# A change to a kernel

A Trainium2 kernel in raw Bass. Each change is traced through the code before it is run; then its result is given, and at the end why.

## The inputs

From the reference program:

~~~python
kernel_name = 'mk_seq_preln_d2_jaxref_r8_de47d8'
~~~

The reference program's inputs, by name, type and shape:

~~~text
L0_attn_x: float32 [32, 256, 128]
L0_attn_Wa: float32 [128, 128]
L0_attn_Wx: float32 [128, 128]
L0_attn_ba: float32 [128]
L0_attn_bx: float32 [128]
L0_attn_Lam: float32 [128]
L0_ffn_router_w: float32 [128, 14]
L0_ffn_w1: float32 [14, 128, 256]
L0_ffn_b1: float32 [14, 256]
L0_ffn_w2: float32 [14, 256, 128]
L0_ffn_b2: float32 [14, 128]
L1_attn_in_proj_w: float32 [800, 128]
L1_attn_conv_w: float32 [512, 1, 4]
L1_attn_conv_b: float32 [512]
L1_attn_dt_bias: float32 [32]
L1_attn_A_log: float32 [32]
L1_attn_D: float32 [32]
L1_attn_norm_w: float32 [256]
L1_attn_out_proj_w: float32 [128, 256]
L1_ffn_norm_scale: float32 [128]
L1_ffn_gate_w: float32 [128, 8]
L1_ffn_gate_b: float32 [8]
L1_ffn_mlp1_w: float32 [8, 128, 512]
L1_ffn_mlp1_b: float32 [8, 512]
L1_ffn_mlp2_w: float32 [8, 256, 128]
L1_ffn_mlp2_b: float32 [8, 128]
~~~

## The kernel

This version passes the check below. Parts that the changes do not touch are left out, as marked.

~~~python
from contextlib import ExitStack
import concourse.bass as bass
from concourse import mybir
F32 = mybir.dt.float32
BF16 = mybir.dt.bfloat16
I32 = mybir.dt.int32
ALU = mybir.AluOpType
ACT = mybir.ActivationFunctionType
AX = mybir.AxisListType
P = 128
D = 128
SEQ = 256
NB = 32
NT = NB * SEQ // P
# ... lines 15 to 17 left out
E1, F1, H1 = 8, 512, 256
NJ0 = -(-(NT + E0) // 4) * 4
NJ1 = -(-(2 * NT + E1) // 4) * 4
NH, HD, ST, DI = 32, 8, 128, 256
Q = 64
NC = SEQ // Q
# ... lines 24 to 63 left out
def setup(nc, m, d):
    with ExitStack() as ctx:
# ... lines 66 to 74 left out
        def _(e):
# ... lines 76 to 80 left out
            dm(m.Gw[:], d.L1_ffn_gate_w)
# ... lines 82 to 85 left out
            dm(m.hv[0:NH, 0:1], col(d.L1_attn_dt_bias))
            dm(m.hv[0:NH, 1:2], col(d.L1_attn_A_log))
# ... lines 88 to 92 left out
            dm(m.Dh[:], d.L1_attn_D.rearrange("(o h) -> o h", o=1).broadcast_to([P, NH]))
            dm(m.gb[:], d.L1_ffn_gate_b.rearrange("(o h) -> o h", o=1).broadcast_to([P, E1]))
# ... lines 95 to 102 left out
        def _(e):
# ... lines 104 to 116 left out
            for b in range(2):
                c(e.memset(m.rh[:, b, :], 0.0))
                for r in range(3):
                    v = m.rh[32 * r:32 * r + 32, b, :].rearrange("p (h l) -> p h l", l=Q)
                    c(e.affine_select(out=v, in_=v, compare_op=ALU.not_equal, fill=-1.0, base=0,
                                      pattern=[[-1, NH], [0, Q]], channel_multiplier=1))
# ... lines 123 to 148 left out
        def _(e):
# ... lines 150 to 155 left out
            c(e.activation(m.hv[0:NH, 2:3], m.hv[0:NH, 1:2], ACT.Exp))
            c(e.mul(m.hv[0:NH, 3:4], m.hv[0:NH, 2:3], -1.0))
# ... lines 158 to 167 left out
        def _(e):
# ... lines 169 to 171 left out
            for k in range(7):
                n = 32 if k == 6 else P
                c(e.tensor_copy(m.WinT[:, k * 128:k * 128 + n], pT[:, k // 4, (k % 4) * 128:(k % 4) * 128 + n]))
# ... lines 175 to 177 left out
            c(e.tensor_scalar(m.Gw[:], m.Gw[:], m.vec[:, 3:4], None, ALU.mult))
def rglru(nc, m, d):
    W = TPS * P
    with ExitStack() as ctx:
# ... lines 182 to 185 left out
        xnT, hT = sb("xnT", [P, 4, W]), sb("hT", [P, 2, W])
# ... lines 187 to 192 left out
        (s_mva, s_xn, s_xT, s_xnT, s_gates, s_tr, s_ti, s_ex, s_at, s_sq, s_rt, s_gi, s_y, s_yT, s_x1, s_mvb, s_hn,
         s_hT, s_hTs, s_log, s_lgd, s_hst0, s_hst1, c_st, c_rs, c_rs2, c_bt) = (sem(n) for n in
            ("mva", "xn", "xT", "xnT", "gates", "tr", "ti", "ex", "at", "sq", "rt", "gi", "y", "yT", "x1", "mvb",
             "hn", "hT", "hTs", "log", "lgd", "hst0", "hst1", "cst", "crs", "crs2", "cbt"))
# ... lines 197 to 200 left out
        def _(e):
            def pre(j, b, q):
# ... lines 203 to 205 left out
                for t in range(TPS):
                    e.bn_stats(sta[:, b, t, :], m.X[:, bass.ds(j * TPS + t, 1), :].rearrange("p c d -> p (c d)")).then_inc(c_st, 1)
# ... lines 208 to 211 left out
            def norm(j, b, mv, rs, out, chain, done):
                e.wait_ge(chain, j * 2 + 2)
                for t in range(TPS):
                    e.tensor_scalar(out[:, b, t, :], m.X[:, bass.ds(j * TPS + t, 1), :].rearrange("p c d -> p (c d)"),
# ... lines 216 to 225 left out
            def decay(j, b, q):
                e.wait_ge(s_ex, j + 1)
                e.tensor_scalar(at[:, b, :], ex[:, b, :], m.vec[:, 4:5], 1.0, ALU.mult, ALU.min).then_inc(s_at, 1)
                e.wait_ge(s_at, j + 1)
                e.tensor_tensor(sq[:, b, :], at[:, b, :], at[:, b, :], ALU.mult).then_inc(s_sq, 1)
                e.wait_ge(s_ti, j + 1)
                e.scalar_tensor_tensor(out=gi[:, b, :], in0=ti[:, b, :], scalar=1.0, in1=xnT[:, b, :],
                                       op0=ALU.add, op1=ALU.mult).then_inc(s_gi, 1)
            def scan(j, b, q):
# ... lines 235 to 238 left out
                for g in range(2):
                    v = slice(g * SEQ, (g + 1) * SEQ)
                    ins = e.tensor_tensor_scan(yf[:, b, v], at[:, b, v], bt[:, b, v], 0.0, ALU.mult, ALU.add)
                ins.then_inc(s_y, 1)
            def post(j, b, q):
                e.wait_ge(s_yT, j + 1)
                x = m.X[:, bass.ds(j * TPS, TPS), :].rearrange("p c d -> p (c d)")
# ... lines 246 to 248 left out
                for t in range(TPS):
                    e.bn_stats(stb[:, b, t, :], m.X[:, bass.ds(j * TPS + t, 1), :].rearrange("p c d -> p (c d)")).then_inc(c_rs2, 1)
# ... lines 251 to 254 left out
            def logits(j, b, q):
                e.wait_ge(s_log, j + 1)
                e.tensor_copy(m.lg0[:, bass.ds(j * TPS, TPS), :],
                              pL[:, 0:TPS * E0].rearrange("p (t k) -> p t k", k=E0)).then_inc(s_lgd, 1)
            pipeline(e, NS1, [(3, post), (2, scan), (0, pre), (1, decay), (3, post_norm), (0, pre_norm), (4, logits)])
# ... lines 260 to 273 left out
        def _(e):
            for b in range(2):
                e.dma_start(m.junk[0:1, b:b + 1], d.x[0:1, b:b + 1]).then_inc(s_hst[b], 16)
            def store(j, b, q):
                e.wait_ge(s_hn, j * TPS + TPS)
                e.dma_start(m.h0[bass.ds(j * W, W), :].rearrange("(c p) f -> p c f", p=P), hn[:, b]).then_inc(s_hst[b], 16)
# ... lines 280 to 283 left out
        def _(e):
# ... lines 285 to 312 left out
            def logits(j, b, q):
# ... lines 314 to 316 left out
                for t in range(TPS):
                    ins = e.matmul(pL[:, t * E0:(t + 1) * E0], hT[:, b, t * P:(t + 1) * P], m.Wr[:], start=True, stop=True)
# ... lines 319 to 321 left out
        def _(e):
# ... lines 323 to 327 left out
            def tanhs(j, b, q):
                e.wait_ge(s_gates, j + 1)
                e.activation(tr[:, b, :], pR[:], ACT.Tanh, bias=m.vec[:, 5:6], scale=0.5).then_inc(s_tr, 1)
                e.activation(ti[:, b, :], pI[:], ACT.Tanh, bias=m.vec[:, 6:7], scale=0.5).then_inc(s_ti, 1)
                e.wait_ge(s_tr, j + 1)
                e.activation(ex[:, b, :], tr[:, b, :], ACT.Exp, bias=m.cst[:, 0:1], scale=-0.5 * LN8).then_inc(s_ex, 1)
            def root(j, b, q):
                e.wait_ge(s_sq, j + 1)
                e.activation(rt[:, b, :], sq[:, b, :], ACT.Sqrt, bias=m.cst[:, 1:2], scale=-0.25).then_inc(s_rt, 1)
            def ht(j, b, q):
                e.wait_ge(s_hT, j + 1)
                e.copy(hT[:, b, :], pH[:]).then_inc(s_hTs, 1)
            pipeline(e, NS1, [(2, root), (1, tanhs), (4, ht), (0, xnt)])
def route(nc, m, d, layer):
    E, K, NJ = ((E0, 1, NJ0), (E1, 2, NJ1))[layer]
    lg = (m.lg0, m.lg1)[layer]
    with ExitStack() as ctx:
# ... lines 345 to 365 left out
        lgv = lg[:].rearrange("p t k -> p k t")
# ... lines 367 to 369 left out
        def _(e):
# ... lines 371 to 438 left out
            for k in range(K):
                base = k * NT
                def match(j, b, q, k=k, base=base):
                    if not (k == 0 and isinstance(j, int) and j < 2):
                        e.wait_ge(s_used, j + (base - 1))
                    lan = lanef[:, k, bass.ds(j, 1)]
                    tl = tilf[:, k, bass.ds(j, 1)]
                    e.tensor_scalar(mb[:, b, :], m.ioc[:, 0:P], lan, None, ALU.is_equal).then_inc(s_m, 1)
                    e.tensor_scalar(ma[:, b, :], m.ioc[:, 0:NJ], tl, m.idp1[:, bass.ds(j, 1)],
# ... lines 448 to 482 left out
def experts(nc, m, d, layer):
    E, NJ, F = ((E0, NJ0, F0), (E1, NJ1, F1))[layer]
# ... lines 485 to 488 left out
    with ExitStack() as ctx:
# ... lines 490 to 492 left out
        ix, xs, xT = sb("ix", 1, I32), sb("xs", D), sb("xT", D)
        hb, hh, hT = sb("hb", F), sb("hh", 256), sb("hT", 256)
# ... lines 495 to 497 left out
        s_xTp, s_xT, s_h, s_hb, s_hh, s_hTp, s_hT, s_y, s_yo, s_gm, s_sg, s_ln, s_gl, s_ix = (
            sem(n) for n in ("xTp", "xT", "h", "hb", "hh", "hTp", "hT", "y", "yo", "gm", "sg", "ln", "gl", "ix"))
# ... lines 500 to 503 left out
        def expert_registers(e):
            regs = [e.alloc_register(f"expert{layer}_{i}") for i in range(2 * R)]
            def load(turn):
                e.load(regs, ex[0:1, bass.ds(turn * R, 2 * R)])
# ... lines 508 to 512 left out
        def _(e):
            def index(j, b, q):
# ... lines 515 to 517 left out
                e.tensor_copy(ix[:, b, :], src[:, bass.ds(j, 1)]).then_inc(s_ix, 1)
            def gather(j, b, q):
# ... lines 520 to 523 left out
                e.indirect_dma_start(xs[:, b, :], None, hd, bass.IndirectOffsetOnAxis(ap=ix[:, b, :], axis=0)).then_inc(s_gat[b], 16)
# ... lines 525 to 532 left out
        def _(e):
            load_experts, expert = expert_registers(e)
            def turn_x(j, b, q):
# ... lines 536 to 538 left out
                e.transpose(pX[:, b % 2, 0:P], xs[:, b, :], m.ident[:]).then_inc(s_xTp, 1)
            def up(j, b, q):
# ... lines 541 to 544 left out
                e.matmul(pH[:, b % 2, 0:F], xT[:, b, :], w1[:, bass.ds(r, 1), :].rearrange("p o f -> p (o f)"), start=True, stop=True).then_inc(s_h, 1)
# ... lines 546 to 552 left out
            def down(j, b, q):
# ... lines 554 to 557 left out
                for c in range(2):
                    ins = e.matmul(pY[:, b % 2, 0:P], hT[:, b, c * P:(c + 1) * P],
                                   w2[:, bass.ds(r * 2 + c, 1), :].rearrange("p o f -> p (o f)"), start=c == 0, stop=c == 1)
# ... lines 561 to 563 left out
        def _(e):
# ... lines 565 to 569 left out
            def act(j, b, q):
# ... lines 571 to 575 left out
                else:
# ... lines 577 to 579 left out
                    e.activation(sg[:, b, :], g[:, b, :], ACT.Sigmoid, scale=1.702).then_inc(s_sg, 1)
            def ht(j, b, q):
# ... lines 582 to 584 left out
                e.copy(hT[:, b, :], pT[:, b % 2, 0:256]).then_inc(s_hT, 1)
            pipeline(e, NJ, [(7, ht), (3, xt), (5, act)], R)
        @block.vector
        def _(e):
            load_experts, expert = expert_registers(e)
            def bias1(j, b, q):
# ... lines 591 to 595 left out
                e.tensor_tensor(hb[:, b, :], pH[:, b % 2, 0:F], b1[:, bass.ds(r, 1), :].rearrange("p o f -> p (o f)"), ALU.add).then_inc(s_hb, 1)
            def clip(j, b, q):
                hv = hb[:, b, :].rearrange("p (f two) -> p f two", two=2)
# ... lines 599 to 601 left out
                e.tensor_scalar(g[:, b, :], hv[:, :, 0], 7.0, None, ALU.min).then_inc(s_gm, 1)
                e.tensor_scalar(ln[:, b, :], hv[:, :, 1], 7.0, -7.0, ALU.min, ALU.max).then_inc(s_ln, 1)
# ... lines 604 to 608 left out
            def bias2(j, b, q):
# ... lines 610 to 613 left out
                e.tensor_tensor(yo[:, b, :], pY[:, b % 2, 0:P], b2[:, bass.ds(r, 1), :].rearrange("p o f -> p (o f)"), ALU.add).then_inc(s_yo, 1)
            pipeline(e, NJ, [(DOWN, bias2)] + [(5, glu)] * layer + [(UP, bias1)] + [(UP, clip)] * layer, R, load_experts)
        @block.sync
        def _(e):
            def store(j, b, q):
                e.wait_ge(s_yo, j + 1)
                e.dma_start(ys[bass.ds(j * P, P), :], yo[:, b, :]).then_inc(s_sto[b], 16)
# ... lines 621 to 623 left out
def mamba(nc, m, d):
    with ExitStack() as ctx:
        sb = lambda n, s, t=F32: ctx.enter_context(nc.sbuf_tensor("m_" + n, s, t))
        sem = lambda n: m.sem("m_" + n)
        yg, un, uT = sb("yg", [P, 2, 2, D]), sb("un", [P, 2, 2, D]), sb("uT", [P, 2, SEQ])
        sta, mva, rsa = sb("sta", [P, 2, 2, 6]), sb("mva", [P, 2, 2, 2]), sb("rsa", [P, 2, 2, 2])
        stc, mvc, rsc = sb("stc", [P, 2, 2, 6]), sb("mvc", [P, 2, 2, 2]), sb("rsc", [P, 2, 6, 2])
        acc, xc = sb("acc", [P, 4, SEQ]), sb("xc", [P, 4, SEQ])
        dtr, dab, dln, dmx = (sb(n, [NH, SEQ]) for n in ("dtr", "dab", "dln", "dmx"))
        dt, dA, acs = sb("dt", [NH, 2, SEQ]), sb("dA", [NH, SEQ]), sb("acs", [NH, 2, SEQ])
        nr, r2 = sb("nr", [NH, SEQ]), sb("r2", [NH, 2 * Q])
        p1, p2, pm = sb("p1", [NH, SEQ]), sb("p2", [NH, SEQ]), sb("pm", [NH, SEQ], BF16)
        ew, dtt = sb("ew", [P, 2, 2, 4, NH]), sb("dtt", [P, 2, 2, NH])
        xs, xd, sz = (sb(n, [P, 2, 2, DI]) for n in ("xs", "xd", "sz"))
        xdt = sb("xdt", [P, 2, DI])
        cbs, cbm = sb("cbs", [P, 2, 384]), sb("cbm", [P, 2, 2, Q])
        x1, x23, x3b = sb("x1", [Q, 2, DI]), sb("x23", [P, 2, 2, DI]), sb("x3b", [Q, 2, DI])
        E, M = sb("E", [P, 2, 512]), sb("M", [P, 4, 512])
        t1, y, gt, gT = sb("t1", [P, 2, DI]), sb("y", [P, 2, DI]), sb("gt", [P, 2, 2, DI]), sb("gT", [P, 512])
        ss, rr = sb("ss", [P, 2, 2]), sb("rr", [P, 2, 2, 2])
        h1, hT = sb("h1", [P, 2, 2, D]), sb("hT", [P, SEQ])
        done_with = m.lg0[:].rearrange("p t k -> p (t k)")
        v = done_with[:, 0:4 * D].rearrange("p (b t f) -> p b t f", b=2, t=2)
        sqj = done_with[:, 4 * D:4 * D + DI]
        bank = [ctx.enter_context(nc.psum_tensor(f"m_b{k}", [P, 512], F32)) for k in range(4)]
        pArg = ctx.enter_context(nc.psum_tensor("m_arg", [P, 2, 512], F32))
        pD = ctx.enter_context(nc.psum_tensor("m_D", [P, 2, 512], F32))
        k = {n: sem(n) for n in (
            "x2", "mva", "cst", "rs", "un", "uT_p", "uT", "conv_p", "dt_p", "z_p", "xp", "acc0", "acc", "xc", "sz",
            "dtr", "dtc", "sp", "dtv", "hmv", "hm", "acs", "p", "q", "lp", "rows", "argd", "arg", "E", "M", "D", "O",
            "t1", "xd0", "xd", "Y", "gt", "ss", "rr", "gT_p", "gT", "out", "x3", "mvc", "cst3", "rs3", "v", "h1",
            "hT_p", "hT", "gate", "lg", "x4", "hm_p", "ew", "xT_p", "cb_p", "xs", "cbs", "xdt", "xm", "xoff", "x23",
# ... lines 656 to 671 stand in the diff
                i = place - back
                other, name = uses[i % len(uses)]
                jj = j + (lag - other) + i // len(uses)
                if isinstance(j, int):
                    if jj < 0:
                        if i // len(uses) < -8:
                            return
                        continue
                    if jj >= NB:
                        continue
                e.wait_ge(k[name], jj + 1)
                return
        def tiles(j, n=2):
            return m.X[:, bass.ds(j * 2, n), :]
        row = lambda a: a.rearrange("p c d -> p (c d)")
        @block.sync
        def _(e):
            e.dma_start(m.w1b, d.L1_ffn_mlp1_w.rearrange("e p f -> p e f")).then_inc(k["w"], 16)
            e.dma_start(m.b1b, d.L1_ffn_mlp1_b.rearrange("(o e) f -> o e f", o=1).broadcast_to([P, E1, F1])).then_inc(k["w"], 16)
            e.dma_start(m.w2b, d.L1_ffn_mlp2_w.rearrange("e (c p) f -> p (e c) f", p=P)).then_inc(k["w"], 16)
            e.dma_start(m.b2b, d.L1_ffn_mlp2_b.rearrange("(o e) f -> o e f", o=1).broadcast_to([P, E1, D])).then_inc(k["w"], 16)
# ... lines 693 to 701 left out
                    for c in range(2):
                        o = t * 128 + c * Q
                        e.dma_start(m.rh[96 + 3 * c:99 + 3 * c, t, :].rearrange("r (h l) -> r h l", l=Q),
                                    m.lp[0:96, b, o:o + Q]).then_inc(k[f"rows{t}"], 16)
                return piece
            def store(j, b, q):
                e.wait_ge(k["h1"], j * 2 + 2)
                e.dma_start(m.h1d[bass.ds(j * SEQ, SEQ), :].rearrange("(c p) f -> p c f", p=P), h1[:, b]).then_inc(s_st[b], 16)
            pipeline(e, NB, timeline([(43.5, store), (21.5, rows(0)), (24.5, rows(1))]))
            e.wait_ge(k["w"], 64)
            for b in range(2):
                e.wait_ge(s_st[b], 16 * (NB // 2 + 1))
        @block.tensor
# ... lines 715 to 725 stand in the diff
                    ins.then_inc(k["conv_p"], 1)
# ... lines 727 to 733 stand in the diff
            def exponents(u):
                def piece(j, b, q):
                    t = u // 4
                    if u % 4 == 0:
                        e.wait_ge(k[f"rows{t}"], j * 32 + 32)
                    if not (early(j, 1) and u < 2):
                        e.wait_ge(k["E"], j * 8 + (u - 1))
                    e.matmul(pArg[:, u % 2, :], m.lp[0:102, b, t * P:(t + 1) * P],
                             m.rh[0:102, t, (u % 4) * 512:(u % 4 + 1) * 512], start=True, stop=True).then_inc(k["arg"], 1)
                return piece
            def diagonal(u):
                def piece(j, b, q):
                    t = u // 4
                    e.wait_ge(k["M"], j * 8 + (u + 1))
                    if u == 0:
                        e.wait_ge(k["xm"], j * 2 + 2)
                    if u % 4 == 0 and not early(j, 1):
                        e.wait_ge(k["Y"], j * 8 + 4 * (t - 1))
                    for i in range(4):
                        hp = (u % 4) * 4 + i
                        ins = e.matmul(pD[:, t, hp * 32:hp * 32 + 32], M[:, u % 4, i * P:(i + 1) * P],
                                       m.xm[:, b, t, hp * 32:hp * 32 + 32], start=True, stop=True)
                    ins.then_inc(k["D"], 1)
                return piece
            def off_diagonal(j, b, q):
# ... lines 759 to 765 stand in the diff
                e.matmul(O[0:Q, DI:2 * DI], cbs[:, b, P:P + Q], x23[:, b, 0, :], start=True, stop=True)
                e.matmul(O[Q:P, DI:2 * DI], cbs[:, b, P + Q:2 * P], x23[:, b, 1, :], start=True, stop=False, skip_group_check=True)
                e.matmul(O[Q:P, DI:2 * DI], cbs[0:Q, b, 2 * P + Q:3 * P], x3b[:, b, :], start=False, stop=True,
                         skip_group_check=True).then_inc(k["O"], 1)
# ... lines 770 to 807 stand in the diff
                                       m.WoT[:, c, :], start=c == 0, stop=c == 1)
# ... lines 809 to 830 stand in the diff
            e.preload_act_table_set("natural_log_exp_and_others")
            def softplus(j, b, q):
                e.wait_ge(k["dt_p"], j + 1)
                if not early(j, 1):
                    e.wait_ge(k["sp"], j)
                e.activation(dtr[:], bank[3][0:NH, 0:SEQ], ACT.Identity, bias=m.hv[0:NH, 0:1], scale=1.0).then_inc(k["dtr"], 1)
                e.wait_ge(k["dtr"], j + 1)
                e.activation(dab[:], dtr[:], ACT.Abs).then_inc(k["dtc"], 1)
                e.wait_ge(k["dtc"], j * 3 + 1)
                e.activation(dab[:], dab[:], ACT.Exp, scale=-1.0).then_inc(k["dtc"], 1)
                e.wait_ge(k["dtc"], j * 3 + 2)
                if not early(j, 1):
                    e.wait_ge(k["dtv"], j)
                e.activation(dln[:], dab[:], ACT.Ln, bias=m.cst[0:NH, 2:3], scale=1.0).then_inc(k["dtc"], 1)
            def conv_input(h):
                def piece(j, b, q):
                    if not early(j, 2):
                        e.wait_ge(k["acc"], j * 4 - 4)
                    if not early(j, 1):
                        e.wait_ge(k["xc"], j)
                    e.wait_ge(k["conv_p"], j * 2 + (h + 1))
                    e.copy(m.xp[:, b, 2 * h:2 * h + 2, 3:3 + SEQ], bank[h][:].rearrange("p (c l) -> p c l", c=2)).then_inc(k["xp"], 1)
                    for c in range(2):
                        ch = 2 * h + c
                        ins = e.activation(acc[:, ch, :], bank[h][:, c * SEQ:(c + 1) * SEQ], ACT.Identity,
                                           bias=m.cb[:, ch:ch + 1], scale=m.cw[:, ch, 3:4])
                    ins.then_inc(k[("acc0a", "acc0")[h]], 1)
                return piece
            def part0(j, b, q):
# ... lines 860 to 865 left out
            def part1(j, b, q):
# ... lines 867 to 870 left out
            def part2(j, b, q):
# ... lines 872 to 875 left out
            def keep_uT(j, b, q):
# ... lines 877 to 879 left out
                e.copy(uT[:, b, :], bank[0][:, 0:SEQ]).then_inc(k["uT"], 1)
            def decay(u):
                def piece(j, b, q):
                    e.wait_ge(k["arg"], j * 8 + (u + 1))
                    if not (early(j, 1) and u < 2):
                        e.wait_ge(k["M"], j * 8 + (u - 1))
                    e.activation(E[:, u % 2, :], pArg[:, u % 2, :], ACT.Exp).then_inc(k["E"], 1)
                return piece
            def boundary_decays(j, b, q):
                e.wait_ge(k["hm_p"], j + 1)
                if not early(j, 2):
                    e.wait_ge(k["t1"], j - 1)
# ... lines 892 to 894 left out
                e.activation(ew[:, b].rearrange("p t k h -> p (t k h)"), bank[0][:, 0:2 * P], ACT.Exp)
                e.copy(dtt[:, b].rearrange("p t h -> p (t h)"), bank[0][:, 2 * P:2 * P + 2 * NH]).then_inc(k["ew"], 1)
            def silu(j, b, q):
# ... lines 898 to 904 left out
                e.activation(sz[:, b].rearrange("p t f -> p (t f)"), bank[2][:], ACT.Silu).then_inc(k["sz"], 1)
                e.preload_act_table_set("natural_log_exp_and_others")
            def keep_x(j, b, q):
# ... lines 908 to 911 left out
                e.copy(xs[:, b].rearrange("p t f -> p (t f)"), bank[1][:]).then_inc(k["xs"], 1)
            def keep_bc(j, b, q):
# ... lines 914 to 917 left out
                e.copy(cbs[:, b, :], bank[2][:, 0:384]).then_inc(k["cbs"], 1)
            def spread_x(j, b, q):
# ... lines 920 to 925 left out
            def square_sum(t):
                def piece(j, b, q):
                    e.wait_ge(k["gt"], j * 2 + (t + 1))
                    if not early(j, 2):
                        e.wait_ge(k["rr"], j * 2 - 2)
                    if not (early(j, 1) and t == 0):
                        e.wait_ge(k["ss"], j * 2 + t)
                    e.activation(sqj, gt[:, b, t, :], ACT.Square, accum_out=ss[:, b, t:t + 1]).then_inc(k["ss"], 1)
                return piece
            def keep_gT(j, b, q):
                e.wait_ge(k["gT_p"], j + 1)
                if not early(j, 1):
                    e.wait_ge(k["out"], j)
                e.copy(gT[:], bank[1][:]).then_inc(k["gT"], 1)
            def scale_h(j, b, q):
                e.wait_ge(k["rs3"], j * 6 + 6)
                e.wait_ge(k["v"], j * 2 + 2)
                e.wait_ge(s_st[b], q * 16 + 16)
                if not early(j, 2):
                    e.wait_ge(k["hT_p"], j - 1)
                for t in range(2):
                    e.mul(h1[:, b, t, :], v[:, b, t, :], rsc[:, b, 5, t:t + 1]).then_inc(k["h1"], 1)
            def keep_hT(j, b, q):
                e.wait_ge(k["hT_p"], j + 1)
                if not early(j, 1):
# ... lines 951 to 961 stand in the diff
                if not early(j, 2):
                    e.wait_ge(k["hm_p"], j - 1)
                    e.wait_ge(k["q"], j * 2 - 2)
                e.wait_ge(k["dtr"], j + 1)
                e.tensor_scalar(dmx[:], dtr[:], 0.0, None, ALU.max).then_inc(k["sp"], 1)
                e.wait_ge(k["sp"], j + 1)
                e.wait_ge(k["dtc"], j * 3 + 3)
                e.tensor_tensor(dt[:, b, :], dmx[:], dln[:], ALU.add).then_inc(k["dtv"], 1)
                e.wait_ge(k["dtv"], j + 1)
                e.tensor_scalar(dA[:], dt[:, b, :], m.hv[0:NH, 3:4], None, ALU.mult).then_inc(k["dA"], 1)
                e.wait_ge(k["dA"], j + 1)
                e.tensor_tensor_scan(acs[:, b, :], m.rst[0:NH, :], dA[:], 0.0, ALU.mult, ALU.add).then_inc(k["acs"], 1)
            def boundary_sums(j, b, q):
# ... lines 975 to 978 left out
                c(e.tensor_tensor(nr[:].rearrange("h (c l) -> h c l", l=Q), a[:, :, Q - 1:Q].broadcast_to([NH, NC, Q]), a, ALU.subtract))
# ... lines 980 to 987 left out
            def taps(*steps):
                def piece(j, b, q):
                    for h, tap in steps:
                        for ch in (2 * h, 2 * h + 1):
                            if tap == 0:
                                e.wait_ge(k["xp"], j * 2 + (h + 1))
                                e.wait_ge(k[("acc0a", "acc0")[h]], j + 1)
                            else:
                                e.wait_ge(k["cst"], j * 8 + (4 * h + 2 * (tap - 1) + ch % 2 + 1))
                            ins = e.scalar_tensor_tensor(out=acc[:, ch, :], in0=m.xp[:, b, ch, tap:tap + SEQ],
                                                         scalar=m.cw[:, ch, tap:tap + 1], in1=acc[:, ch, :],
                                                         op0=ALU.mult, op1=ALU.add)
                            ins.then_inc(k["cst"] if tap < 2 else k["acc"], 1)
                return piece
            def add_expert(j, b, q):
                e.wait_ge(k["yg"], j * 32 + 32)
                for t in range(2):
                    x = m.X[:, bass.ds(j * 2 + t, 1), :].rearrange("p c d -> p (c d)")
                    e.scalar_tensor_tensor(out=x, in0=yg[:, b, t, :], scalar=m.wt0[:, bass.ds(j * 2 + t, 1)], in1=x,
# ... lines 1007 to 1011 left out
                for t in range(2):
                    e.bn_stats(sta[:, b, t, :], m.X[:, bass.ds(j * 2 + t, 1), :].rearrange("p c d -> p (c d)")).then_inc(k["mva"], 1)
# ... lines 1014 to 1017 left out
            def norm_u(j, b, q):
# ... lines 1019 to 1021 left out
                for t in range(2):
                    e.tensor_scalar(un[:, b, t, :], m.X[:, bass.ds(j * 2 + t, 1), :].rearrange("p c d -> p (c d)"),
                                    mva[:, b, t, 0:1], rsa[:, b, 1, t:t + 1], ALU.subtract, ALU.mult).then_inc(k["un"], 1)
            def masked(u):
                def piece(j, b, q):
                    e.wait_ge(k["E"], j * 8 + (u + 1))
                    if u == 0:
                        e.wait_ge(k["cbm"], j * 4 + 4)
                    if not (early(j, 1) and u < 4):
                        e.wait_ge(k["D"], j * 8 + (u - 3))
                    e.scalar_tensor_tensor(out=M[:, u % 4, :].rearrange("p (h l) -> p h l", l=Q),
                                           in0=E[:, u % 2, :].rearrange("p (h l) -> p h l", l=Q), scalar=1.0,
                                           in1=cbm[:, b, u // 4, :].unsqueeze(1).broadcast_to([P, 8, Q]),
                                           op0=ALU.min, op1=ALU.mult).then_inc(k["M"], 1)
                return piece
            def far(j, b, q):
# ... lines 1038 to 1040 left out
                dec = lambda p0, p1_, t: ew[p0:p1_, b, t, 0, :].unsqueeze(2).broadcast_to([p1_ - p0, NH, HD])
                hv = lambda a: a.rearrange("p (h e) -> p h e", e=HD)
                e.tensor_tensor(hv(t1[Q:P, 0, :]), hv(bank[2][Q:P, 0:DI]), dec(Q, P, 0), ALU.mult)
                e.tensor_tensor(hv(t1[:, 1, :]), hv(bank[2][:, DI:2 * DI]), dec(0, P, 1), ALU.mult).then_inc(k["t1"], 1)
            def own(t):
                def piece(j, b, q):
                    e.wait_ge(k["D"], j * 8 + 4 * (t + 1))
                    e.wait_ge(k["xd"], j * 2 + (t + 1))
                    if not early(j, 1):
                        e.wait_ge(k["gt"], j * 2 + (t - 1))
                    for a in range(2):
                        for c in range(2):
                            o = y[c * Q:(c + 1) * Q, t].rearrange("p (h a e) -> p h a e", a=2, e=HD)[:, :, a, :]
                            i1 = xd[c * Q:(c + 1) * Q, b, t].rearrange("p (h a e) -> p h a e", a=2, e=HD)[:, :, a, :]
                            i0 = pD[a * Q:(a + 1) * Q, t].rearrange("p (h a c e) -> p h a c e", a=2, c=2, e=HD)[:, :, a, c, :]
                            e.tensor_tensor(o, i0, i1, ALU.add).then_inc(k["Y"], 1)
                return piece
            def times_dt(j, b, q):
                e.wait_ge(k["xs"], j + 1)
                e.wait_ge(k["ew"], j + 1)
# ... lines 1061 to 1063 left out
                e.tensor_tensor(xdt[:].rearrange("p t (h e) -> p (t h) e", e=HD), xs[:, b].rearrange("p t (h e) -> p (t h) e", e=HD),
                                dtt[:, b].rearrange("p t h -> p (t h)").unsqueeze(2).broadcast_to([P, 2 * NH, HD]), ALU.mult).then_inc(k["xdt"], 1)
            def times_decays(j, b, q):
# ... lines 1067 to 1069 left out
                e.tensor_tensor(x23[:, b].rearrange("p i (h e) -> p i h e", e=HD),
                                xdt[:, 0, :].rearrange("p (h e) -> p h e", e=HD).unsqueeze(1).broadcast_to([P, 2, NH, HD]),
                                ew[:, b, 0, 2:4, :].unsqueeze(3).broadcast_to([P, 2, NH, HD]), ALU.mult).then_inc(k["x23"], 1)
            def residual(j, b, q):
                e.wait_ge(k["out"], j + 1)
                e.wait_ge(k["rr"], j * 2 + 2)
                for t in range(2):
                    x = m.X[:, bass.ds(j * 2 + t, 1), :].rearrange("p c d -> p (c d)")
                    ins = e.scalar_tensor_tensor(out=x, in0=bank[3][:, t * P:(t + 1) * P], scalar=rr[:, b, 1, t:t + 1], in1=x,
                                                 op0=ALU.mult, op1=ALU.add)
                ins.then_inc(k["x3"], 1)
                e.wait_ge(k["x3"], j + 1)
# ... lines 1082 to 1084 left out
                for t in range(2):
                    e.bn_stats(stc[:, b, t, :], m.X[:, bass.ds(j * 2 + t, 1), :].rearrange("p c d -> p (c d)")).then_inc(k["mvc"], 1)
                e.wait_ge(k["mvc"], j * 4 + 2)
                alone(e, m)
                for t in range(2):
                    e.bn_aggr(mvc[:, b, t, :], stc[:, b, t, :]).then_inc(k["mvc"], 1)
            def normalise(j, b, q):
                e.wait_ge(k["rs3"], j * 6 + 6)
                if not early(j, 2):
                    e.wait_ge(k["h1"], j * 2 - 2)
                for t in range(2):
                    e.tensor_scalar(v[:, b, t, :], m.X[:, bass.ds(j * 2 + t, 1), :].rearrange("p c d -> p (c d)"),
                                    mvc[:, b, t, 0:1], rsc[:, b, 1, t:t + 1], ALU.subtract, ALU.mult).then_inc(k["v"], 1)
                e.wait_ge(k["v"], j * 2 + 2)
                x = tiles(j)
# ... lines 1100 to 1113 stand in the diff
        def _(e):
            def fetch(j, b, q):
                if not early(j, 1):
                    e.wait_ge(k["yg"], j * 32)
                alone(e, m)
                e.tensor_copy(m.idx[:, 0:2], m.pos0[:, bass.ds(j * 2, 2)]).then_inc(k["idx"], 1)
                e.wait_ge(k["idx"], j + 1)
                if not early(j, 2):
                    e.wait_ge(k["x2"], j * 2 - 2)
                alone(e, m)
                for t in range(2):
                    e.indirect_dma_start(yg[:, b, t, :], None, m.y0, bass.IndirectOffsetOnAxis(ap=m.idx[:, t:t + 1], axis=0)).then_inc(k["yg"], 16)
            def rstd_u(j, b, q):
                e.wait_ge(k["mva"], j * 4 + 4)
# ... lines 1128 to 1133 left out
            def rest1(j, b, q):
                e.wait_ge(k["p"], j * 3 + 1)
                e.tensor_tensor(p1[:], acs[:, b, :], m.lp[0:32, b, :], ALU.subtract).then_inc(k["q"], 1)
            def rest2(j, b, q):
# ... lines 1138 to 1140 left out
            def times_D(j, b, q):
                e.wait_ge(k["xs"], j + 1)
                if not early(j, 2):
                    e.wait_ge(k["Y"], j * 8 - 8)
                hv = lambda a: a.rearrange("p t (h e) -> p t h e", e=HD)
                e.tensor_tensor(hv(xd[:, b]), hv(xs[:, b]), m.Dh[:].unsqueeze(1).unsqueeze(3).broadcast_to([P, 2, NH, HD]), ALU.mult).then_inc(k["xd0"], 1)
            def add_far(j, b, q):
                e.wait_ge(k["t1"], j + 1)
                e.wait_ge(k["xd0"], j + 1)
                fetched(j)
                e.tensor_tensor(xd[Q:P, b, 0, :], xd[Q:P, b, 0, :], t1[Q:P, 0, :], ALU.add).then_inc(k["xd"], 1)
                e.wait_ge(k["xd"], j * 2 + 1)
                e.tensor_tensor(xd[:, b, 1, :], xd[:, b, 1, :], t1[:, 1, :], ALU.add).then_inc(k["xd"], 1)
            def gated(t):
                def piece(j, b, q):
                    e.wait_ge(k["Y"], j * 8 + 4 * (t + 1))
                    e.wait_ge(k["sz"], j + 1)
                    if not early(j, 2):
                        e.wait_ge(k["gT_p"], j - 1)
                        e.wait_ge(k["ss"], j * 2 - 2)
                    e.tensor_tensor(gt[:, b, t], y[:, t], sz[:, b, t], ALU.mult).then_inc(k["gt"], 1)
                return piece
            def chunk_decays(j, b, q):
# ... lines 1164 to 1167 left out
                w = lambda t, i: ew[0:Q, b, t, i, :].unsqueeze(2).broadcast_to([Q, NH, HD])
# ... lines 1169 to 1172 left out
            def causal_bc(j, b, q):
                e.wait_ge(k["cbs"], j + 1)
# ... lines 1175 to 1177 left out
                for t in range(2):
                    for g in range(2):
                        r = slice(g * Q, (g + 1) * Q)
                        e.tensor_tensor(cbm[r, b, t, :], cbs[r, b, t * 2 * P + g * Q:t * 2 * P + (g + 1) * Q], m.causal[r, :], ALU.mult).then_inc(k["cbm"], 1)
                        e.wait_ge(k["cbm"], j * 4 + (t * 2 + g + 1))
            def rstd_gated(j, b, q):
                e.wait_ge(k["ss"], j * 2 + 2)
                if not early(j, 2):
                    e.wait_ge(k["x3"], j - 1)
# ... lines 1187 to 1189 left out
                c(e.tensor_tensor(rr[:, b, 1, :], rr[:, b, 0, :], m.mhalf[:, 0:2], ALU.pow))
            def rstd_h(j, b, q):
                e.wait_ge(k["mvc"], j * 4 + 4)
                if not early(j, 2):
                    e.wait_ge(k["h1"], j * 2 - 2)
                alone(e, m)
                c = Chain(e, k["rs3"], 6, j, m)
                var = mvc[:, b, :, 1]
                r = lambda i: rsc[:, b, i, :]
                c(e.tensor_scalar(r(0), var, EPS, None, ALU.add))
                c(e.tensor_tensor(r(1), r(0), m.mhalf[:, 0:2], ALU.pow))
                c(e.tensor_tensor(r(2), r(1), r(1), ALU.mult))
                c(e.tensor_tensor(r(3), r(2), var, ALU.mult))
# ... lines 1203 to 1210 stand in the diff
        ix = ctx.enter_context(nc.sbuf_tensor("c_ix", [P, 4, 2], I32))
        sem = lambda n: m.sem("c_" + n)
        s_ix, s_a, s_x, s_out = (sem(n) for n in ("ix", "a", "x", "out"))
        s_g = [sem(f"g{i}") for i in range(4)]
        block = ctx.enter_context(nc.Block())
        @block.gpsimd
        def _(e):
            def gather(q, b, first):
                if not first:
                    e.wait_ge(s_x, q * 4 + (b - 3))
                alone(e, m)
                t = q * 4 + b
                e.tensor_copy(ix[:, b, :], m.pos1[:, :, bass.ds(t, 1)].rearrange("p k o -> p (k o)")).then_inc(s_ix, 1)
                e.wait_ge(s_ix, t + 1)
                alone(e, m)
                for i in range(2):
                    e.indirect_dma_start(yg[:, b, i, :], None, m.y1, bass.IndirectOffsetOnAxis(ap=ix[:, b, i:i + 1], axis=0)).then_inc(s_g[b], 16)
# ... lines 1228 to 1233 left out
        def _(e):
            with e.Fori(0, NT // 4, 1) as q:
                for b in range(4):
                    t = q * 4 + b
                    x = m.X[:, bass.ds(t, 1), :].rearrange("p c d -> p (c d)")
                    e.wait_ge(s_g[b], q * 32 + 32)
                    for i, s in ((0, s_a), (1, s_x)):
                        e.scalar_tensor_tensor(out=x, in0=yg[:, b, i, :], scalar=m.wt1[:, i, bass.ds(t, 1)], in1=x,
# ... lines 1242 to 1245 left out
        def _(e):
            with e.Fori(0, NT // 4, 1) as q:
                e.wait_ge(s_x, q * 4 + 4)
                e.dma_start(out[bass.ds(q * 4 * P, 4 * P), :].rearrange("(c p) f -> p c f", p=P),
                            m.X[:, bass.ds(q * 4, 4), :]).then_inc(s_out, 16)
# ... lines 1251 to 1253 left out
def build(nc, d, out):
    m = Memory()
    with ExitStack() as ctx:
# ... lines 1257 to 1271 left out
        m.Wr, m.Gw, m.gb = sb("Wr", [P, E0]), sb("Gw", [P, E1]), sb("gb", [P, E1])
        m.vec = sb("vec", [P, 8])
        m.hv = sb("hv", [P, 4])
        m.cw, m.cb, m.Dh = sb("cw", [P, 4, 4]), sb("cb", [P, 4]), sb("Dh", [P, NH])
        m.WinT, m.WoT = sb("WinT", [P, 800]), sb("WoT", [P, 2, D])
        m.ident, m.ones = sb("ident", [P, P]), sb("ones", [P, P])
        m.onesb, m.before = sb("onesb", [P, P], BF16), sb("before", [P, P], BF16)
        m.causal, m.ioc = sb("causal", [P, Q]), sb("ioc", [P, NJ1])
        m.idp1, m.mhalf, m.cst = sb("idp1", [P, NT]), sb("mhalf", [P, 4]), sb("cst", [P, 4])
        m.rst = sb("rst", [P, SEQ])
        m.rh, m.lp = sb("rh", [P, 2, 2048], BF16), sb("lp", [P, 2, SEQ], BF16)
        m.hm, m.xm, m.xp = sb("hm", [P, 2, SEQ]), sb("xm", [P, 2, 2, 512]), sb("xp", [P, 2, 4, 3 + SEQ])
        m.junk, m.junka, m.junkv = sb("junk", [P, 8]), sb("junka", [P, 1]), sb("junkv", [P, 1])
        m.lg0, m.lg1 = sb("lg0", [P, NT, E0]), sb("lg1", [P, NT, E1])
# ... lines 1286 to 1293 left out
        m.w1b, m.b1b, m.w2b, m.b2b = cut(0, E1, F1), cut(4096, E1, F1), cut(8192, 2 * E1, D), cut(10240, E1, D)
# ... lines 1295 to 1306 left out
def kernel(**inputs):
# ... lines 1308 to 1312 left out
    for name, value in inputs.items():
        a = np.ascontiguousarray(value)
        if name == "L0_attn_x":
            a = a.reshape(NB * SEQ, D)
# ... lines 1317 to 1319 left out
    out = nc.dram_tensor("out_dram", (NB * SEQ, D), F32, kind="ExternalOutput").ap()
    build(nc, d, out)
    r = run(nc, [arrays], core_ids=[0])
    return r.results[0]["out_dram"].reshape(NB, SEQ, D)
~~~

## The check

Each version is built for the chip and then run in the instruction-level simulator with its race detector on. The run must end, and the outputs must be finite and agree with the reference within bounds. A version can fail by a data race, a semaphore race, a deadlock, NaN or inf, wrong values, a read of memory that it has not written, or a refusal by the build. The simulator fills memory that was never written with NaN and refuses most reads of bytes that still belong to an earlier tile.

## Change 1, to the kernel above

~~~diff
--- before.py
+++ after.py
@@ -656,16 +656,17 @@
             "cbm", "idx", "yg", "dA", "rows0", "rows1", "w")}
         s_st = [sem("st0"), sem("st1")]
         block = ctx.enter_context(nc.Block())
-        BANK = {"ew": (0, 18.5), "uT": (0, 14.0), "acc0a": (0, 15.5),
-                "acc0": (1, 16.5), "hT": (1, 44.0), "gT": (1, 38.0), "xs": (1, 23.0),
-                "t1": (2, 25.8), "sz": (2, 20.2), "cbs": (2, 23.1),
-                "lg": (3, 45.0), "x3": (3, 39.2), "dtr": (3, 15.4)}
+        BANK = {"ew": (0, 18.5), "uT": (0, 12.5), "lg": (0, 45.3), "acc0a": (0, 15.0),
+                "acc0": (1, 16.2), "hT": (1, 43.4), "gT": (1, 37.0), "xs": (1, 23.4),
+                "t1": (2, 26.2), "sz": (2, 20.2), "cbs": (2, 23.5),
+                "x3": (3, 38.7), "dtr": (3, 13.3)}
         USES = {n: [(int(at // 8), name) for name, (bank_, at) in sorted(BANK.items(), key=lambda x: x[1][1] % 8) if bank_ == n]
                 for n in range(4)}
         at = {name: time for name, (_, time) in BANK.items()}
+        UNIT = (26.0, 26.85, 27.7, 28.55, 29.4, 31.5, 32.35, 33.2)
         k["acc0a"] = sem("acc0a")
-        def bank_free(e, n, me, j):
-            uses = USES[n]
+        def bank_free(e, me, j):
+            uses = USES[BANK[me][0]]
             place = [u[1] for u in uses].index(me)
             lag = uses[place][0]
             for back in range(1, len(uses) * 12):
@@ -715,11 +716,11 @@
         def _(e):
             def project_dt(j, b, q):
                 e.wait_ge(k["uT"], j + 1)
-                bank_free(e, 3, "dtr", j)
+                bank_free(e, "dtr", j)
                 e.matmul(bank[3][0:NH, 0:SEQ], m.WinT[:, 768:800], uT[:, b, :], start=True, stop=True).then_inc(k["dt_p"], 1)
             def project_conv(h):
                 def piece(j, b, q):
-                    bank_free(e, h, ("acc0a", "acc0")[h], j)
+                    bank_free(e, ("acc0a", "acc0")[h], j)
                     for c in range(2):
                         w = 256 + (2 * h + c) * P
                         ins = e.matmul(bank[h][:, c * SEQ:(c + 1) * SEQ], m.WinT[:, w:w + P], uT[:, b, :], start=True, stop=True)
@@ -727,7 +728,7 @@
                 return piece
             def turn_u(j, b, q):
                 e.wait_ge(k["un"], j * 2 + 2)
-                bank_free(e, 0, "uT", j)
+                bank_free(e, "uT", j)
                 for t in range(2):
                     ins = e.transpose(bank[0][:, t * P:(t + 1) * P], un[:, b, t, :], m.ident[:])
                 ins.then_inc(k["uT_p"], 1)
@@ -759,7 +760,7 @@
                 e.wait_ge(k["x23"], j + 1)
                 e.wait_ge(k["xoff"], j + 1)
                 e.wait_ge(k["cbs"], j + 1)
-                bank_free(e, 2, "t1", j)
+                bank_free(e, "t1", j)
                 alone(e, m)
                 O = bank[2]
                 e.matmul(O[Q:P, 0:DI], cbs[0:Q, b, Q:P], x1[:, b, :], start=True, stop=True)
@@ -770,38 +771,38 @@
             def turn_decays(j, b, q):
                 e.wait_ge(k["hm"], j + 1)
                 e.wait_ge(k["dtv"], j + 1)
-                bank_free(e, 0, "ew", j)
+                bank_free(e, "ew", j)
                 for t in range(2):
                     e.transpose(bank[0][:, t * P:(t + 1) * P], m.hm[:, b, t * P:(t + 1) * P], m.ident[:])
                 for t in range(2):
                     ins = e.transpose(bank[0][:, 2 * P + t * NH:2 * P + (t + 1) * NH], dt[:, b, t * P:(t + 1) * P], m.ident[0:NH, 0:NH])
                 ins.then_inc(k["hm_p"], 1)
             def project_z(j, b, q):
-                bank_free(e, 2, "sz", j)
+                bank_free(e, "sz", j)
                 for t in range(2):
                     ins = e.matmul(bank[2][:, t * DI:(t + 1) * DI], uT[:, b, t * P:(t + 1) * P], m.WinT[:, 0:DI], start=True, stop=True)
                 ins.then_inc(k["z_p"], 1)
             def turn_x(j, b, q):
                 e.wait_ge(k["xc"], j + 1)
-                bank_free(e, 1, "xs", j)
+                bank_free(e, "xs", j)
                 for t in range(2):
                     for c in range(2):
                         ins = e.transpose(bank[1][:, t * DI + c * P:t * DI + (c + 1) * P], xc[:, c, t * P:(t + 1) * P], m.ident[:])
                 ins.then_inc(k["xT_p"], 1)
             def product_bc(j, b, q):
-                bank_free(e, 2, "cbs", j)
+                bank_free(e, "cbs", j)
                 e.matmul(bank[2][:, 0:SEQ], xc[:, 2, 0:P], xc[:, 3, :], start=True, stop=True)
                 e.matmul(bank[2][:, SEQ:SEQ + P], xc[:, 2, P:SEQ], xc[:, 3, P:SEQ], start=True, stop=True).then_inc(k["cb_p"], 1)
             def turn_gated(j, b, q):
                 e.wait_ge(k["gt"], j * 2 + 2)
-                bank_free(e, 1, "gT", j)
+                bank_free(e, "gT", j)
                 for c in range(2):
                     for t in range(2):
                         ins = e.transpose(bank[1][:, c * SEQ + t * P:c * SEQ + (t + 1) * P], gt[:, b, t, c * P:(c + 1) * P], m.ident[:])
                 ins.then_inc(k["gT_p"], 1)
             def project_out(j, b, q):
                 e.wait_ge(k["gT"], j + 1)
-                bank_free(e, 3, "x3", j)
+                bank_free(e, "x3", j)
                 for t in range(2):
                     for c in range(2):
                         ins = e.matmul(bank[3][:, t * P:(t + 1) * P], gT[:, c * SEQ + t * P:c * SEQ + (t + 1) * P],
@@ -809,22 +810,22 @@
                 ins.then_inc(k["out"], 1)
             def turn_h(j, b, q):
                 e.wait_ge(k["h1"], j * 2 + 2)
-                bank_free(e, 1, "hT", j)
+                bank_free(e, "hT", j)
                 for t in range(2):
                     ins = e.transpose(bank[1][:, t * P:(t + 1) * P], h1[:, b, t, :], m.ident[:])
                 ins.then_inc(k["hT_p"], 1)
             def gate(j, b, q):
                 e.wait_ge(k["hT"], j + 1)
-                bank_free(e, 3, "lg", j)
-                for t in range(2):
-                    ins = e.matmul(bank[3][:, t * E1:(t + 1) * E1], hT[:, t * P:(t + 1) * P], m.Gw[:], start=True, stop=True)
+                bank_free(e, "lg", j)
+                for t in range(2):
+                    ins = e.matmul(bank[0][:, t * E1:(t + 1) * E1], hT[:, t * P:(t + 1) * P], m.Gw[:], start=True, stop=True)
                 ins.then_inc(k["gate"], 1)
             pipeline(e, NB, timeline(
                 [(at["uT"], turn_u), (at["dtr"], project_dt), (at["acc0a"], project_conv(0)), (at["acc0"], project_conv(1)),
                  (at["ew"], turn_decays), (at["sz"], project_z), (at["xs"], turn_x), (at["cbs"], product_bc),
                  (at["t1"], off_diagonal)]
-                + [(24.5 + u + 0.01 * (u < 2), exponents(u)) for u in range(8)]
-                + [(26.9 + u, diagonal(u)) for u in range(8)]
+                + [(25.0, exponents(0)), (25.1, exponents(1))] + [(UNIT[u] + 0.4, exponents(u + 2)) for u in range(6)]
+                + [(UNIT[u] + 1.0, diagonal(u)) for u in range(8)]
                 + [(at["gT"], turn_gated), (at["x3"], project_out), (at["hT"], turn_h), (at["lg"], gate)]))
         @block.scalar
         def _(e):
@@ -951,11 +952,11 @@
                     e.wait_ge(k["gate"], j)
                 e.copy(hT[:], bank[1][:, 0:SEQ]).then_inc(k["hT"], 1)
             pipeline(e, NB, timeline(
-                [(15.1, keep_uT), (15.7, softplus), (16.05, conv_input(0)), (17.1, conv_input(1)),
-                 (18.2, part0), (19.2, part1), (20.2, part2), (19.1, boundary_decays), (22.05, silu), (23.3, keep_x),
-                 (23.6, keep_bc), (25.0, spread_x)]
-                + [(26.0 + u, decay(u)) for u in range(8)]
-                + [(33.05, square_sum(0)), (37.6, square_sum(1)), (38.1, keep_gT), (43.05, scale_h), (44.3, keep_hT)]))
+                [(13.05, keep_uT), (13.9, softplus), (15.9, conv_input(0)), (17.0, conv_input(1)),
+                 (18.4, part0), (19.4, part1), (20.4, part2), (19.2, boundary_decays), (22.1, silu), (24.0, keep_x),
+                 (24.1, keep_bc), (25.6, spread_x)]
+                + [(UNIT[u], decay(u)) for u in range(8)]
+                + [(32.8, square_sum(0)), (36.9, square_sum(1)), (37.7, keep_gT), (42.9, scale_h), (44.3, keep_hT)]))
         @block.vector
         def _(e):
             def running_sums(j, b, q):
@@ -1100,14 +1101,14 @@
                 e.tensor_tensor(x, x, v[:, b], ALU.add).then_inc(k["x4"], 1)
             def gate_logits(j, b, q):
                 e.wait_ge(k["gate"], j + 1)
-                e.tensor_tensor(m.lg1[:, bass.ds(j * 2, 2), :], bank[3][:, 0:2 * E1].rearrange("p (t k) -> p t k", t=2),
+                e.tensor_tensor(m.lg1[:, bass.ds(j * 2, 2), :], bank[0][:, 0:2 * E1].rearrange("p (t k) -> p t k", t=2),
                                 m.gb[:].unsqueeze(1).broadcast_to([P, 2, E1]), ALU.add).then_inc(k["lg"], 1)
             pipeline(e, NB, timeline(
-                [(11.2, add_expert), (13.2, norm_u), (16.2, running_sums), (17.2, boundary_sums), (18.25, taps((0, 0), (0, 1))),
-                 (20.25, taps((0, 2), (1, 0))), (21.25, taps((1, 1), (1, 2))), (24.1, times_dt), (25.1, times_decays),
-                 (27.4, far)]
-                + [(26.3 + u, masked(u)) for u in range(8)]
-                + [(31.4, own(0)), (35.9, own(1)), (39.7, residual), (42.4, normalise), (45.5, gate_logits)]))
+                [(6.5, add_expert), (11.0, norm_u), (16.4, running_sums), (17.4, boundary_sums), (18.2, taps((0, 0), (0, 1))),
+                 (19.9, taps((0, 2), (1, 0))), (21.0, taps((1, 1), (1, 2))), (24.7, times_dt), (25.2, times_decays),
+                 (27.2, far)]
+                + [(UNIT[u] + 0.3, masked(u)) for u in range(8)]
+                + [(30.3, own(0)), (35.3, own(1)), (39.3, residual), (42.1, normalise), (46.2, gate_logits)]))
             e.wait_ge(k["w"], 64)
             e.tensor_scalar(m.w1b, m.w1b, m.vec[:, 3:4], None, ALU.mult).then_inc(k["lg"], 1)
         @block.gpsimd
@@ -1203,8 +1204,8 @@
                 c(e.tensor_scalar(r(4), r(3), EPS, None, ALU.add))
                 c(e.tensor_tensor(r(5), r(4), m.mhalf[:, 0:2], ALU.pow))
             pipeline(e, NB, timeline(
-                [(6.1, fetch), (12.1, rstd_u), (18.6, rest1), (19.6, rest2), (24.6, chunk_decays), (25.0, causal_bc),
-                 (26.1, times_D), (28.1, add_far), (32.1, gated(0)), (37.1, gated(1)), (38.7, rstd_gated), (40.2, rstd_h)]))
+                [(4.5, fetch), (8.1, rstd_u), (18.8, rest1), (19.8, rest2), (25.3, chunk_decays), (24.8, causal_bc),
+                 (26.1, times_D), (28.1, add_far), (31.0, gated(0)), (36.2, gated(1)), (37.8, rstd_gated), (40.2, rstd_h)]))
 def combine(nc, m, out):
     with ExitStack() as ctx:
         yg = ctx.enter_context(nc.sbuf_tensor("c_yg", [P, 4, 2, D], F32))
~~~

### Trace

1. Hunks in order.
   - BANK: "lg" goes from PSUM bank 3 to bank 0, and most of the other times shift. UNIT is new. `bank_free` takes the bank from `USES[BANK[me][0]]`.
   - Tensor calls lose the bank argument. `gate` writes `bank[0]` instead of `bank[3]`. Exponents and diagonals take times from UNIT.
   - Scalar and vector timelines are retimed. `gate_logits` reads `bank[0]`. `add_expert` goes from 11.2 to 6.5.
   - Gpsimd is retimed: `fetch` 4.5, `rstd_u` 8.1, `gated(0)` 31.0, and `causal_bc` now precedes `chunk_decays`.
   - No shape changes and nothing is allocated.

2. `timeline` and `pipeline` are left out. The line `int(at // 8), name` sorted by `% 8` gives their period: piece time t for tile j stands at t + 8j, with lag t//8. A wait is safe from deadlock when its producer stands earlier on this axis; exceptions need a closer look.

3. Does `bank_free` name the right bank at every call? The tensor writes are uT, acc0a, ew and lg to bank 0; acc0, xs, gT and hT to bank 1; t1, sz and cbs to bank 2; dtr and x3 to bank 3. Each equals the first field in BANK. Project_conv's `bank[h]` matches acc0a=0, acc0=1. `gate` and `gate_logits` both name bank[0], columns 0:16, so the reader finds written bytes.

4. Bank 0 order mod 8: ew 2.5, uT 4.5, lg 5.3, acc0a 7.0.
   - ew (18.5) is drained by boundary_decays at 19.2; the next uT stands at 20.5.
   - uT is drained by keep_uT at 13.05, that is 21.05; the lg of an older tile stands at 45.3 − 24 = 21.3.
   - lg is drained at 46.2 − 24 = 22.2; acc0a stands at 23.0.
   - acc0a is drained at 15.9; ew stands at 18.5.
   The number: lg with j=0 has predecessor uT, lag 5 − 1, so jj = 4 and it waits `uT` ≥ 5. acc0a with j=4 has predecessor lg, jj = 4 + (1 − 5) = 0, and waits `lg` ≥ 1. For j=0..3 that jj is negative, `continue` goes on to uT, jj=j, which is the true previous use. With symbolic middle j the first candidate stands. For the last lg, j=31, uT gives jj=35 ≥ 32 and is skipped; ew gives 31+3=34 and is skipped; acc0a of the row before gives 34 and is skipped; then lg itself at jj=30, wait 31. That reader was indeed the last but one `lg`, and uT, acc0a and ew were drained before it through the same chain.

5. Could PE write bank 0 while VectorE reads lg, the collision the Trainium skill's PSUM page reports as an error? The next PE write there is acc0a, whose wait is `e.wait_ge(k[name], jj + 1)` on "lg", incremented by the reading `tensor_tensor` itself. Scalar reads of bank 0 follow PE semaphores after that write. Ordered.

6. Other banks.
   - Bank 1: acc0 16.2, drained 17.0; hT 19.4, drained 20.3; gT 21.0, drained 21.7; xs 23.4, drained 24.0; acc0 24.2.
   - Bank 2: cbs 23.5, drained 24.1; t1 26.2, drained 27.2; sz 28.2, drained 30.1; cbs 31.5.
   - Bank 3: dtr 13.3, drained 13.9; x3 14.7, drained 15.3; dtr 21.3.
   Every drain precedes the next writer.

7. Front chain: fetch 4.5, add_expert 6.5, rstd_u 8.1, norm_u 11.0, turn_u 12.5, keep_uT 13.05, project_dt 13.3, softplus 13.9, running_sums 16.4. project_conv has no uT wait of its own. Does it still follow project_dt? On PE, 13.3 precedes 15.0 and 16.2 with `e.wait_ge(k["uT"], j + 1)` already passed. softplus waits `sp` ≥ j, met by running_sums of the tile before at 8.4. `fetch` reuses yg after `x2` ≥ 2j−2, two tiles back, and idx after `yg` ≥ 32j.

8. Middle: part0 18.4, rest1 18.8, part1 19.4, rest2 19.8, part2 20.4, rows(0) 21.5. taps end at 21.0, silu 22.1, turn_x 23.4. product_bc has no xc wait but follows turn_x on PE at 23.5. times_dt 24.7 follows xs 24.0; times_decays 25.2 and chunk_decays 25.3 precede off_diagonal 26.2. causal_bc 24.8 follows cbs 24.1 and needs nothing from chunk_decays in its printed lines, so that swap holds.

9. Eight-unit section. exponents(u+2) at UNIT[u]+0.4 needs decay(u) at UNIT[u]; masked +0.3 and diagonal +1.0 follow. masked(3), 28.85, waits `D` ≥ 8j: diagonal(7) of the last tile, 34.2 − 8 = 26.2. decay(1), 26.85, waits `M` ≥ 8j: masked(7), 25.5. diagonal(4), 30.4, waits `Y` ≥ 8j: own(1), 27.3.

10. An inversion: exponents(1) of tile j+1 stands at 33.1 and waits `E` ≥ 8(j+1), which needs decay(7) of tile j at 33.2. Is that a cycle? decay(7) needs `arg` 8j+8, from exponents(7) at 31.9, and `M` ≥ 8j+6, from masked(5) at 31.8. The next PE piece is diagonal(6) at 33.35, so nothing Scalar meets up to 33.2 comes from a PE piece behind 33.1. PE merely stalls; no cycle.

11. Do shared counters keep order across tiles? arg: 31.9, then 33.0. E: 33.2, then 34.0. M: 33.5, then 34.3. D: 34.2, then 35.0. Y: own 30.3, 35.3, 38.3. gt: 31.0, 36.2, 39.0. ss: 32.8, 36.9, 40.8. All ascend, so each threshold counts the intended increments.

12. Tail: own(0) 30.3 after diagonal(3) 29.55 and add_far 28.1; gated(0) 31.0; own(1) 35.3; gated(1) 36.2; gT 37.0; keep_gT 37.7; rstd_gated 37.8; project_out 38.7; residual 39.3; rstd_h 40.2; normalise 42.1; scale_h 42.9; turn_h 43.4; keep_hT 44.3; gate 45.3; gate_logits 46.2. own's reuse of y waits `gt` ≥ 2j+t−1, met at 23.0 and 28.2.

13. `fetched(j)` is not printed. add_far (mod 4.1, lag 3) preceded fetch mod 6.1 before and still precedes 4.5, so the newest fetch in front of it stays tile j+2. The guards inside left-out lines cannot be checked; rows(1) at 24.5 does come after exponents(7) of the preceding tile at 23.9.

14. Forecast: no printed wait closes a cycle and no bank user outruns a drain. The riskiest new access is the gate matmul in bank 0 between uT and acc0a; `bank_free` on "uT", then on "lg", closes it. The arithmetic is unchanged, so a pass is expected, with the remaining doubt in unseen lines.

Verdict before the run: it passes the check (chance of passing: 86 in 100).

### Result

The version passed the check.

## Why change 1 passed

A near version failed with a data race:

~~~text
PsumBankConflict: PSUM bank conflict (core 0): DVE READ(m_b3) and the earlier PE WRITE(m_b3) both use PSUM bank 3, partitions 0-31, and nothing orders them: the earlier instruction is PE instruction #982 and engine DVE is only synchronized with PE instructions through #981.
Prior Instruction I-3662 :  PE Matmult wait:S[m_dtr]>=3 out=[dt.float32@m_b3_set+256:[[512, 32], [1, 256]]] in=[dt.float32@m_uT_set+256:[[512, 128], [1, 256]], dt.float32@WinT_set+768:[[800, 128], [1, 32]]] start_tensor_calc=True stop_tensor_calc=True tile_size=(128, 32) tile_position=(0, 0)  update:S[m_dt_p]++1
[cut]
~~~

From that version to this one (the hunks that bear on the fault; 4 others are left out):

~~~diff
--- before.py
+++ after.py
@@ -657,10 +657,10 @@
         s_st = [sem("st0"), sem("st1")]
         block = ctx.enter_context(nc.Block())
-        BANK = {"ew": ("0", 18.5), "uT": ("0", 13.8), "acc0a": ("0", 15.0),
-                "acc0": ("1", 16.2), "hT": ("1", 43.4), "gT": ("1", 37.0), "xs": ("1", 23.4),
-                "t1": ("2", 26.2), "sz": ("2", 20.2), "cbs": ("2", 23.5),
-                "x3": ("3 left", 38.7), "lg": ("3 left", 45.3), "dtr": ("3 right", 14.8)}
+        BANK = {"ew": (0, 18.5), "uT": (0, 12.5), "lg": (0, 45.3), "acc0a": (0, 15.0),
+                "acc0": (1, 16.2), "hT": (1, 43.4), "gT": (1, 37.0), "xs": (1, 23.4),
+                "t1": (2, 26.2), "sz": (2, 20.2), "cbs": (2, 23.5),
+                "x3": (3, 38.7), "dtr": (3, 13.3)}
         USES = {n: [(int(at // 8), name) for name, (bank_, at) in sorted(BANK.items(), key=lambda x: x[1][1] % 8) if bank_ == n]
-                for n in ("0", "1", "2", "3 left", "3 right")}
+                for n in range(4)}
         at = {name: time for name, (_, time) in BANK.items()}
         UNIT = (26.0, 26.85, 27.7, 28.55, 29.4, 31.5, 32.35, 33.2)
@@ -718,5 +718,5 @@
                 e.wait_ge(k["uT"], j + 1)
                 bank_free(e, "dtr", j)
-                e.matmul(bank[3][0:NH, SEQ:2 * SEQ], m.WinT[:, 768:800], uT[:, b, :], start=True, stop=True).then_inc(k["dt_p"], 1)
+                e.matmul(bank[3][0:NH, 0:SEQ], m.WinT[:, 768:800], uT[:, b, :], start=True, stop=True).then_inc(k["dt_p"], 1)
             def project_conv(h):
                 def piece(j, b, q):
~~~

The easiest break is PSUM bank 3, shared by `dtr` (PE writes, ScalarE reads) and `x3` (PE writes, VectorE reads). `"x3": (3, 38.7), "dtr": (3, 13.3)` keeps both in one `USES` list, so `bank_free` makes each PE write wait for the previous user's reader. Recounted: `x3` of tile 0 waits `dtr` ≥ 4, and `dtr` of tile 4 gets jj = 4 + (1 − 4) − 1 = 0 and waits `x3` ≥ 1, which `residual` increments on its bank read.

The near version split the bank into "3 left" and "3 right" and moved dt to columns `SEQ:2 * SEQ`. `dtr` was alone in its list and waited only for itself: the message prints `wait:S[m_dtr]>=3` on a write at `m_b3_set+256`, which is tile 3. On the printed axis `project_dt` of tile 3 stands at 38.8, just after `project_out` of tile 0 at 38.7. The DVE read is therefore likely `residual` of tile 0, synchronized through #981 and not with #982; the message does not name it.

The deciding rule, in the message and on the Trainium skill's PSUM page, is bank and 32-partition quadrant: disjoint columns still conflict. The page reports such pairs raising an error on trn2; this kernel on a chip is not run.

The trace in hindsight. The forecast was right. Steps 3 and 6 decided it: "dtr and x3 to bank 3", each drain before the next writer. Step 6 compared timeline places only, which order nothing between engines; the ordering is the `x3` ≥ 1 and `dtr` ≥ 4 waits, which it did not compute. Step 14 put the main risk in bank 0, while the near run failed in bank 3.

Step 5, "The next PE write there is acc0a", is false at the tail: for tiles 28 to 30 it is the next `lg`, which waits for its own predecessor, so the conclusion stands. The other recounted numbers hold.

Steps 2 and 13 rested on left-out `timeline`, `pipeline` and `fetched`; the pass settles those doubts for this simulator run only.

To carry over. When a change regroups users of a PSUM bank, check that every user sharing bank and quadrant, at whatever columns, stays in one waiting chain, and compute the actual wait between each reader and the next PE write.
